# A change to a kernel

A Trainium2 kernel in raw Bass. Each change is traced through the code before it is run; then its result is given, and at the end why.

## The inputs

From the reference program:

~~~python
kernel_name = 'mk_gnn_preln_d2_gnn_r64_0b1a18'
~~~

The reference program's inputs, by name, type and shape:

~~~text
x: float32 [50000, 128]
src: int32 [12500]
dst: int32 [12500]
edge_attr_128: float32 [12500, 128]
edge_weight: float32 [12500]
L0_gnn_W_weight: float32 [128, 128]
L0_gnn_W_bias: float32 [128]
L1_gnn_W: float32 [4, 128, 128]
L1_gnn_We: float32 [4, 128, 128]
L1_gnn_att_src: float32 [4, 128]
L1_gnn_att_dst: float32 [4, 128]
L1_gnn_att_edge: float32 [4, 128]
L1_gnn_bias: float32 [4, 128]
L1_gnn_ln_gamma: float32 [4, 128]
L1_gnn_ln_beta: float32 [4, 128]
~~~

## The kernel

This version passes the check below. Parts that the changes do not touch are left out, as marked.

~~~python
import concourse.bass as bass
from concourse import mybir
from contextlib import ExitStack
F32 = mybir.dt.float32
I32 = mybir.dt.int32
BF16 = mybir.dt.bfloat16
ALU = mybir.AluOpType
ACT = mybir.ActivationFunctionType
AX = mybir.AxisListType
D = 128
N = 50000
E = 12500
L = 4
P = 125
C = E // P
Q = 4
# ... lines 17 to 24 stand in the diff
BIG = 1e30
NOWHERE = 1 << 23
SHARES = [8, 3, 3, 3, 3]
def gnn_kernel(nc, x, src, dst, ea, ew, w0, b0, wg, we, att_s, att_d, att_e, bg, gamma, beta, out):
    ctx = ExitStack()
    with ctx:
        ctx.enter_context(nc.allow_non_contiguous_dma(reason="a few hundred single elements, once"))
        def sb(name, shape, dt=F32):
            return ctx.enter_context(nc.sbuf_tensor(name, shape, dt))
        def sem(name):
            return ctx.enter_context(nc.semaphore(name))
        class Signal:
            def __init__(self, name):
                self.s, self.base = sem(name), 0
            def at(self, n):
                return self.s, self.base + n
        signals = {}
        def signal(*names):
            for n in names:
                if n not in signals:
                    signals[n] = Signal(n)
            got = [signals[n] for n in names]
            return got if len(got) > 1 else got[0]
        S = sb("S", [P, C, D])
        T = sb("T", [P, C, D])
        R = sb("R", [P, C + 1, D])
        X = R[:, 1:1 + 2 * DS * Q, :].rearrange("p (b r) f -> p b r f", b=2)
        YB = sb("Y", [D, DS, Q, D])
        Y = YB[0:P, :, :, :]
        XT = sb("XT", [D, NS, Q * P])
# ... lines 55 to 62 left out
        GC = sb("GC", [D, L])
        BC = sb("BC", [D, L])
        G3 = sb("G3", [P, D])
        B3 = sb("B3", [P, D])
# ... lines 67 to 76 left out
        keep, knext, rep, first, last, pen, penf, cont = (cols(n) for n in (
            "keep", "knext", "rep", "first", "last", "pen", "penf", "cont"))
        srcI, dstI, repI = (cols(n, I32) for n in ("srcI", "dstI", "repI"))
        wE, lg, ls, run, mx, tmp, alpha, aself, isq = (cols(n) for n in (
            "wE", "lg", "ls", "run", "mx", "tmp", "alpha", "aself", "isq"))
        AE = sb("AE", [P, C, L])
        AL = sb("AL", [P, C, L])
        INFO = sb("INFO", [P, C, 2])
        INFG = sb("INFG", [P, C, 2])
        SCS = sb("SCS", [P, C, 2])
        SCT = sb("SCT", [P, C, 2])
        st = sb("st", [P, 4, Q, 6])
        mv = sb("mv", [P, DS, Q, 2])
        rt = sb("rt", [P, DS, Q])
        nm = sb("nm", [P, DS, Q])
# ... lines 92 to 97 stand in the diff
        def tiles_of(bank):
            return bank[:, :].rearrange("p (a f) -> p a f", a=Q)
        PT, PZ = banks[0:4], [tiles_of(b) for b in banks[4:8]]
        DPT, DPZ = banks[0:3], [tiles_of(b) for b in banks[3:8]]
        info_t = nc.dram_tensor("info_t", [N, 2], F32, kind="Internal").ap()
        row_t = nc.dram_tensor("row_t", [E, D], F32, kind="Internal").ap()
# ... lines 104 to 111 stand in the diff
        class Chain:
            def __init__(self, dve, name, per=0):
                self.dve, self.done, self.per, self.n, self.base = dve, signal(name), per, 0, 0
            def turn(self, i):
                self.base, self.n = i * self.per, 0
            def add(self, ins):
                ins.then_inc(self.done.s, 1)
                self.n += 1
            def wait(self):
                self.dve.wait_ge(*self.done.at(self.base + self.n))
# ... lines 122 to 124 left out
            def end(self, total=None):
                self.done.base += self.base + self.n if total is None else total
# ... lines 127 to 131 left out
        def roots(v, s):
            return nc.scalar.activation(rt[:, s, :], v, ACT.Sqrt, bias=epsc[:, 0:1])
        def wide(v, n=Q):
            return v.unsqueeze(2).broadcast_to([P, n, D])
        def transposes(ps, tiles):
            for a, t in enumerate(tiles):
                ins = nc.tensor.transpose(ps[:, a * P:(a + 1) * P], t, ident[0:P, 0:P])
            return ins
        def products(pz, xt, w, bias):
# ... lines 141 to 148 left out
        def gather(pool, to, idx, table, rows, done):
            pool.indirect_dma_start(to, None, table, bass.IndirectOffsetOnAxis(ap=idx, axis=0),
                                    bounds_check=rows - 1, oob_is_err=False).then_inc(done, 16)
        def scatter(pool, table, idx, rows, frm, done):
            pool.indirect_dma_start(table, bass.IndirectOffsetOnAxis(ap=idx, axis=0), frm, None,
                                    bounds_check=rows - 1, oob_is_err=False).then_inc(done, 16)
# ... lines 155 to 189 left out
        with nc.Block() as block:
            @block.sync
            def _(sp):
                for a, b in ((WR, wg.rearrange("l k j -> k l j")), (WER, we.rearrange("l k j -> k l j")),
# ... lines 194 to 199 left out
                    sp.dma_start(a, b).then_inc(s_w, 16)
                dv = dst.rearrange("(p c) -> p c", p=P)
                sp.wait_ge(s_halo, 1)
                sp.dma_start(DH[:, 1:C + 1], dv).then_inc(s_meta, 16)
                sp.dma_start(DH[1:P, 0:1], dv[0:P - 1, C - 1:C]).then_inc(s_meta, 16)
                sp.dma_start(DH[0:P - 1, C + 1:C + 2], dv[1:P, 0:1]).then_inc(s_meta, 16)
                sp.dma_start(wE[:, :], ew.rearrange("(p c) -> p c", p=P)).then_inc(s_meta, 16)
                sp.dma_start(srcI[:, :], src.rearrange("(p c) -> p c", p=P)).then_inc(s_idx, 16)
                sp.dma_start(dstI[:, :], dv).then_inc(s_idx, 16)
                sp.wait_ge(s_bs, 1)
# ... lines 210 to 229 left out
            def _(pool):
# ... lines 231 to 240 left out
                nc.gpsimd.affine_select(out=MF[:, :], in_=MF[:, :], compare_op=ALU.is_gt, fill=0.0,
                                        base=0, pattern=[[1, P]], channel_multiplier=-1)
                nc.gpsimd.affine_select(out=MB[:, :], in_=MB[:, :], compare_op=ALU.is_gt, fill=0.0,
                                        base=0, pattern=[[-1, P]], channel_multiplier=1)
# ... lines 245 to 363 left out
        XSRC_EARLY = C // 2
        with nc.Block() as block:
# ... lines 366 to 370 left out
            def _(dve):
# ... lines 372 to 376 left out
                nc.vector.tensor_scalar(lg[:, :], run[:, :], 1.0, None, ALU.max).then_inc(s_degm, 1)
# ... lines 378 to 392 left out
            def _(pe):
# ... lines 394 to 396 left out
                def transpose(g):
                    if g >= 2:
                        pe.wait_ge(s_eac, g - 1)
                    transposes(PT[g % 2], [R[:, 1 + g * Q + a, :] for a in range(Q)]).then_inc(s_eaT, 1)
                transpose(0)
                for g in range(EG):
# ... lines 403 to 407 left out
                    for a in range(Q):
                        ins = nc.tensor.matmul(PZ[g % 2][0:P, 0, a * L:(a + 1) * L],
                                               XT[:, g % 2, a * P:(a + 1) * P], VE[:, :], start=True, stop=True)
# ... lines 411 to 414 left out
                                     stop=True).then_inc(seg.carried.s, 1)
            @block.scalar
            def _(act):
                act.wait_ge(s_degm, 1)
                nc.scalar.activation(ls[:, :], lg[:, :], ACT.Sqrt).then_inc(s_degr, 1)
                for g in range(EG):
                    act.wait_ge(s_eaT, g + 1)
                    if g >= 2:
# ... lines 423 to 647 stand in the diff
            def slot(t, u):
                for offset, op in (then if then and t >= HALF else ops):
                    if 0 <= t - offset < items:
                        op(t - offset, (u - offset) % NS)
            end = items + max(offset for offset, _ in ops)
            if unrolled:
                for t in range(end):
                    slot(t, t % NS)
                return
            head = -(-max(offset for offset, _ in ops) // NS) or 1
            for t in range(head * NS):
                slot(t, t % NS)
            parts = [(head, HALF // NS, ops), (HALF // NS, items // NS, then)] if then else [
                (head, items // NS, ops)]
            for first_turn, turns, part in parts:
# ... lines 663 to 686 left out
        class Norm:
# ... lines 688 to 696 left out
            def statistics(self, n, r):
                v = self.frm(n, r)
                take_wait(self.t + r % 2 * 2)
                for a in range(Q):
                    ins = nc.vector.bn_stats(self.st[:, r % 2, a, :], v[:, a, :])
                ins.then_inc(self.counted, 1)
            def aggregate(self, n, r):
                self.dve.wait_ge(self.counted, n + 1)
                take_wait(self.t + r % 2 * 2 + 1)
                for a in range(Q):
                    ins = nc.vector.bn_aggr(self.mv[:, r, a, :], self.st[:, r % 2, a, :])
                ins.then_inc(self.aggregated, 1)
            def root(self, act, n, r):
                act.wait_ge(self.aggregated, n + 1)
                nc.scalar.activation(self.rt[:, r, :], self.mv[:, r, :, 1], ACT.Sqrt,
                                     bias=epsc[:, 0:1]).then_inc(self.rooted, 1)
            def invert(self, n, r):
                self.dve.wait_ge(self.rooted, n + 1)
                nc.vector.reciprocal(self.rr[:, r, :], self.rt[:, r, :]).then_inc(self.inverted, 1)
            def scale(self, n, r):
                self.dve.wait_ge(self.inverted, n + 1)
                nc.vector.scalar_tensor_tensor(self.nm[:, r, :], self.mv[:, r, :, 0], -1.0, self.rr[:, r, :],
                                               ALU.mult, ALU.mult).then_inc(self.scaled, 1)
            def normal_scalar(self, act, n, r):
                act.wait_ge(self.scaled, n + 1)
                v, o = self.frm(n, r), self.to(n, r)
                for a in range(self.k):
                    ins = nc.scalar.activation(o[:, a, :], v[:, a, :], ACT.Identity,
                                               bias=self.nm[:, r, a:a + 1], scale=self.rr[:, r, a:a + 1])
# ... lines 726 to 734 left out
            def wait(self, eng, n):
                eng.wait_ge(self.by_scalar, n + 1)
                if self.k < Q:
                    eng.wait_ge(self.by_vector, n + 1)
        def carry_in(parts):
# ... lines 740 to 760 left out
            brought.base += 1
            copied.base += 1
            ended.base += parts - 1
        s_iscat = sem("info_scattered")
        s_igat = sem("info_gathered")
        def first_moves(pool, a, b):
            for m in range(a + XSRC_EARLY, b + XSRC_EARLY):
                step, c = divmod(m, C)
                if step == 0:
                    gather_x(pool, S, srcI, c, c + 1, s_xsrc)
                elif step == 1:
                    scatter(pool, info_t, repI[:, c:c + 1], N, INFO[:, c, :], s_iscat)
                elif step == 2:
                    gather_x(pool, T, dstI, c, c + 1, s_xdst)
                else:
# ... lines 776 to 782 stand in the diff
            sem("convS_" + n) for n in ("transposed", "xt_ready", "product_done", "message_ready",
                                        "bias_added", "slope_ready", "leaky_ready", "run_done", "x1_ready"))
        ln1 = Norm("convS_ln1", lambda n, r: group(S, n), lambda n, r: Y[:, r, :, :], 2, 0)
        ln2 = Norm("convS_ln2", lambda n, r: group(S, n), lambda n, r: group(S, n), 2, 1)
        def rows_free(eng, n):
            if not isinstance(n, int) or n >= NS:
                eng.wait_ge(x1_ready, n - (NS - 1))
        with nc.Block() as block:
            @block.tensor
            def _(pe):
                def transpose(n, r):
                    ln1.wait(pe, n)
                    transposes(PT[r], [Y[:, r, a, :] for a in range(Q)]).then_inc(t_done, 1)
                def product(n, r):
                    pe.wait_ge(xt_ready, n + 1)
                    products(PZ[r], XT[:, r, :], W0[:, :], None).then_inc(z_done, 1)
# ... lines 799 to 804 left out
            def _(act):
                act.wait_ge(s_alpha, 1)
                def copy_transposed(n, r):
                    act.wait_ge(t_done, n + 1)
                    nc.scalar.activation(XT[:, r, :], PT[r][:, 0:Q * P], ACT.Relu).then_inc(xt_ready, 1)
                def message(n, r):
                    act.wait_ge(z_done, n + 1)
                    for a in range(Q):
                        ins = nc.scalar.activation(column(R, n, a, 1), PZ[r][0:P, a, :], ACT.Copy,
                                                   scale=scalar_of(alpha, n, a))
                    ins.then_inc(m_ready, 1)
                def slope(n, r):
                    act.wait_ge(biased, n + 1)
                    nc.scalar.mul(Y[:, r, :, :], PZ[r][0:P, :, :], 0.01).then_inc(slope_ready, 1)
                def normalise_part(n, r):
                    rows_free(act, n)
                    ln1.normal_scalar(act, n, r)
# ... lines 822 to 826 left out
            def _(pool):
                def residual(n, r):
                    pool.wait_ge(leaky_ready, n + 1)
                    nc.gpsimd.tensor_tensor(group(S, n), group(S, n), Y[:, r, :, :], ALU.add).then_inc(x1_ready, 1)
                staggered(pool, G, [(0, residual)], unrolled=True)
            @block.vector
            def _(dve):
# ... lines 834 to 837 left out
                def run(a):
                    def step(n, r):
                        if a == 0:
                            dve.wait_ge(m_ready, n + 1)
                        if a or not isinstance(n, int) or n:
                            dve.wait_ge(run_done, n * Q + a)
                        run_on(n, a).then_inc(run_done, 1)
                    return step
                def normalise_part(n, r):
                    rows_free(dve, n)
                    ln1.normal_vector(n, r)
                def leak(n, r):
                    dve.wait_ge(slope_ready, n + 1)
# ... lines 851 to 859 left out
        carry_in(parts=1)
        t_done2, xt_ready2, z_done2, carried2, summed2, leaky_ready2, x1_ready2 = (
            sem("convT_" + n) for n in ("transposed", "xt_ready", "product_done", "carried_added", "sum_ready",
# ... lines 863 to 869 left out
        def rows_free2(eng, n):
            if not isinstance(n, int) or n >= NS:
                eng.wait_ge(x1_ready2, n - (NS - 1))
        with nc.Block() as block:
            @block.sync
            def _(sp):
                for i in range(STORES):
                    c0, c1 = i * STORE * Q, (i + 1) * STORE * Q
                    ln4.wait(sp, (i + 1) * STORE - 1)
                    dma2(sp, x1_v[:, c0:c1, :], R[:, c0 + 1:c1 + 1, :], s_x1)
                    dma2(sp, row_v[:, c0:c1, :], T[:, c0:c1, :], s_rows)
                sp.wait_ge(s_x1, 32 * STORES)
                sp.wait_ge(s_rows, 32 * STORES)
            @block.tensor
            def _(pe):
                def transpose(n, r):
                    ln3.wait(pe, n)
                    transposes(PT[r], [Y[:, r, a, :] for a in range(Q)]).then_inc(t_done2, 1)
                def product(n, r):
                    pe.wait_ge(xt_ready2, n + 1)
                    products(PZ[r], XT[:, r, :], W0[:, :], L).then_inc(z_done2, 1)
                staggered(pe, G, [(3, product), (2, transpose)])
            @block.scalar
            def _(act):
                def copy_transposed(n, r):
                    act.wait_ge(t_done2, n + 1)
                    nc.scalar.activation(XT[:, r, :], PT[r][:, 0:Q * P], ACT.Relu).then_inc(xt_ready2, 1)
                def normalise(n, r):
                    rows_free2(act, n)
                    ln3.normal_scalar(act, n, r)
# ... lines 900 to 931 left out
        s_refresh = sem("s_refreshed")
        def refresh(pool, a, b):
# ... lines 934 to 941 left out
        def attention(l):
            final = l == L - 1
            t_done, xt_ready, z_done, sq_ready, var_ready, rt_ready, copied, inverted, freed, scored = signal(
                "transposed", "xt_ready", "product_done", "squares_ready", "variance_ready", "root_ready",
                "message_copied", "root_inverted", "stream_freed", "scored")
            with nc.Block() as block:
                @block.tensor
                def _(pe):
                    def transpose(n, r):
                        buf, g = (S, T)[r % 2], n // 2
                        if n >= NS:
                            pe.wait_ge(*freed.at(n - NS + 1))
                        transposes(PT[r], [buf[:, g * Q + a, :] for a in range(Q)]).then_inc(t_done.s, 1)
                    def product(n, r):
                        pe.wait_ge(*xt_ready.at(n + 1))
                        if r % 2 == 0 and n >= NS:
                            pe.wait_ge(*copied.at(n - NS + 2))
                        products(PZ[r], XT[:, r, :], WC[:, l, :], l).then_inc(z_done.s, 1)
# ... lines 960 to 970 left out
                def _(act):
                    def copy_transposed(n, r):
                        act.wait_ge(*t_done.at(n + 1))
                        if l == 0:
                            ins = nc.scalar.activation(XT[:, r, :], PT[r][:, 0:Q * P], ACT.Relu)
                        else:
                            ins = nc.scalar.activation(XT[:, r, :], PT[r][:, 0:Q * P], ACT.Identity,
                                                       bias=BC[:, l - 1:l], scale=GC[:, l - 1:l])
                        ins.then_inc(xt_ready.s, 1)
# ... lines 980 to 987 left out
                    def root(n, r):
                        if r % 2 or final:
                            return
                        act.wait_ge(*var_ready.at(n + 2))
                        roots(ss[:, r, :], r).then_inc(rt_ready.s, 2)
                    staggered(act, 2 * G, [(3, root), (0, copy_transposed), (2, message)], unrolled=False)
                @block.vector
                def _(dve):
                    def measure(n, r):
# ... lines 997 to 1029 left out
                    def op(o, a, b, f):
                        ch.link(nc.vector.tensor_tensor(o[:, :], a, b, f))
# ... lines 1032 to 1070 left out
            with nc.Block() as block:
                @block.scalar
                def _(act):
                    def weigh(n, r):
                        for a in BOTH if not isinstance(n, int) or n < HALF else range(Q):
                            ins = nc.scalar.activation(column(R, n, a, 1), column(R, n, a, 1), ACT.Copy,
                                                       scale=scalar_of(alpha, n, a))
# ... lines 1078 to 1081 left out
                def _(dve):
# ... lines 1083 to 1095 left out
                    def run(n, r):
                        dve.wait_ge(*weighted.at(n + 1))
                        for a in range(Q):
                            step(n, a)
# ... lines 1100 to 1119 left out
            sum_ready, summed, rt_ready2, inverted2, scaled, t_ready = signal(
                "sum_ready", "sum_squares_summed", "root_ready", "root_inverted", "gamma_applied", "t_rows_final")
            with nc.Block() as block:
                @block.vector
                def _(dve):
                    def bring_in(carried):
                        def op(n, r):
                            for a in range(Q):
                                ins = nc.vector.scalar_tensor_tensor(
                                    column(T, n, a), carried[:, :], scalar_of(cont, n, a), column(T, n, a),
                                    ALU.mult, ALU.add)
                            ins.then_inc(sum_ready.s, 1)
                        return op
                    def rescale(n, r):
                        dve.wait_ge(*rt_ready2.at(n + 1))
                        nc.vector.reciprocal(rr[:, r, :], rt[:, r, :]).then_inc(inverted2.s, 1)
                        dve.wait_ge(*inverted2.at(n + 1))
                        tg = group(T, n)
                        if not final:
                            nc.vector.tensor_tensor(tg, tg, wide(rr[:, r, :]), ALU.mult).then_inc(t_ready.s, 1)
# ... lines 1140 to 1148 left out
                def _(act):
                    def square(n, r):
                        act.wait_ge(*sum_ready.at(n + 1))
                        for a in range(Q):
                            ins = nc.scalar.activation(Y[:, r, a, :], column(T, n, a), ACT.Square,
                                                       scale=D ** -0.5, accum_out=ss[:, r, a:a + 1])
                        ins.then_inc(summed.s, 1)
                    def root(n, r):
                        act.wait_ge(*summed.at(n + 1))
                        roots(ss[:, r, :], r).then_inc(rt_ready2.s, 1)
                    staggered(act, G, [(1, root), (0, square)])
                if final:
                    @block.gpsimd
                    def _(pool):
                        for c in range(C):
                            pool.wait_ge(*t_ready.at(c // Q + 1))
                            scatter(pool, out, repI[:, c:c + 1], N, T[:, c, :], s_out)
                        pool.wait_ge(s_out, 16 * C)
                else:
                    @block.sync
                    def _(sp):
                        for i in range(STORES):
                            c0, c1 = i * STORE * Q, (i + 1) * STORE * Q
                            sp.wait_ge(*t_ready.at((i + 1) * STORE))
                            dma2(sp, row_v[:, c0:c1, :], T[:, c0:c1, :], s_rows)
                        sp.wait_ge(s_rows, 32 * STORES * (l + 2))
            for sig in (sum_ready, summed, rt_ready2, inverted2, t_ready):
# ... lines 1176 to 1185 stand in the diff
def kernel(**inputs):
    import numpy as np
    import concourse.bacc as bacc
    from concourse.bass_utils import run_bass_kernel_spmd
    nc = bacc.Bacc("TRN2", target_bir_lowering=False, num_devices=1)
    arrays, args = {}, []
    for name in _INS:
        a = np.ascontiguousarray(inputs[name])
        arrays["in_" + name] = a
        args.append(nc.dram_tensor("in_" + name, a.shape, mybir.dt.from_np(a.dtype), kind="ExternalInput").ap())
    out = nc.dram_tensor("out_rows", (N, D), F32, kind="ExternalOutput").ap()
# ... lines 1197 to 1199 left out
~~~

## The check

Each version is built for the chip and then run in the instruction-level simulator with its race detector on. The run must end, and the outputs must be finite and agree with the reference within bounds. A version can fail by a data race, a semaphore race, a deadlock, NaN or inf, wrong values, a read of memory that it has not written, or a refusal by the build. The simulator fills memory that was never written with NaN and refuses most reads of bytes that still belong to an earlier tile.

## Change 1, to the kernel above

~~~diff
--- before.py
+++ after.py
@@ -17,8 +17,8 @@
 NS = 4
 HALF = C // Q // 2
 DS = 5
-ROUND = P * DS * Q
-ROUNDS = N // ROUND
+GROUPS = N // (P * Q)
+STEPS = 2 + L - 1
 SW = 64
 CORE = 112
 EPS = 1e-5
@@ -92,6 +92,10 @@
         epsc = sb("epsc", [P, 1])
         taken = sb("taken", [P, 8])
         rr = sb("rr", [P, DS, Q])
+        rtf = sb("rtf", [P, DS, Q])
+        rrf = sb("rrf", [P, DS, Q])
+        ssf = sb("ssf", [P, DS, Q])
+        FR = sb("FR", [P, 2, Q, D])
         ss = sb("ss", [P, DS, Q])
         car1 = sb("car1", [P, L])
         banks = [ctx.enter_context(nc.psum_tensor(f"bank{b}", [D, 512], F32)) for b in range(8)]
@@ -104,8 +108,8 @@
         x1_t = nc.dram_tensor("x1_t", [E, D], F32, kind="Internal").ap()
         row_v = row_t.rearrange("(p c) f -> p c f", p=P)
         x1_v = x1_t.rearrange("(p c) f -> p c f", p=P)
-        x_v = x.rearrange("(i p r) f -> i p r f", p=P, r=DS * Q)
-        out_v = out.rearrange("(i p r) f -> i p r f", p=P, r=DS * Q)
+        x_v = x.rearrange("(i p r) f -> i p r f", p=P, r=Q)
+        out_v = out.rearrange("(i p r) f -> i p r f", p=P, r=Q)
         def dma2(eng, dst_ap, src_ap, s):
             eng.dma_start(dst_ap[0:CORE], src_ap[0:CORE]).then_inc(s, 16)
             eng.dma_start(dst_ap[CORE:P], src_ap[CORE:P]).then_inc(s, 16)
@@ -423,225 +427,227 @@
                         act.wait_ge(s_aep, g - 1)
                     nc.scalar.activation(XT[:, g % 2, :], PT[g % 2][:, 0:Q * P], ACT.Copy).then_inc(s_eac, 1)
         segbox[0].end()
-        def dense(first_round, rounds, moves, move, arrive):
-            loaded = signal("x_loaded_0", "x_loaded_1")
-            stored = signal("out_stored_0", "out_stored_1")
-            (y_ready, y_part, scales_ready, beta_added, t_done, xt_ready, z_done, slope_ready, sq_ready,
-             var_ready, rt_ready, out_ready, summed, inverted, counted, leaked, joined, multiplied) = signal(
+        def in_rounds(groups):
+            return [(g, k) for r in range(0, groups, DS) for k in range(STEPS) for g in range(r, r + DS)]
+        def staircase(groups):
+            order = [None] * ((groups // DS * STEPS + DS - 1) * DS)
+            for g in range(groups):
+                for k in range(STEPS):
+                    order[((g // DS) * STEPS + k + g % DS) * DS + g % DS] = (g, k)
+            return order
+        def dense(first_group, groups, moves, move, arrive):
+            loaded = [[signal(f"x_loaded_{s}_{b}") for b in range(2)] for s in range(DS)]
+            stored = [[signal(f"out_stored_{s}_{b}") for b in range(2)] for s in range(DS)]
+            (y_ready, y_part, scales_ready, beta_added, t_done, xt_ready, z_done, leaked, sq_ready, var_ready,
+             rt_ready, inverted, counted, joined, summed, last_root, last_inverted, multiplied,
+             out_ready, sloped) = signal(
                 "rows_ready", "rows_ready_scalar", "scales_ready", "beta_added", "transposed", "xt_ready",
-                "product_done", "slope_ready", "squares_ready", "variance_ready", "root_ready", "out_ready",
-                "last_squares_summed", "root_inverted", "statistics_done", "leaky_done", "residual_added",
-                "gamma_multiplied")
-            STEPS = 2 + L - 1
-            K = STEPS * DS
-            ITEMS = K + DS
-            LN = 2 * DS
-            def slots(eng, ahead, behind, slot):
-                def turn(i, b):
-                    first, final = (isinstance(i, int) and i == 0), (isinstance(i, int) and i == rounds - 1)
-                    for n in range(-ahead if first else 0, ITEMS + (behind if final else 0)):
-                        def item(offset):
-                            m = n + offset
-                            if m < 0:
-                                return None if first else (i - 1, 1 - b, m + ITEMS)
-                            if m >= ITEMS:
-                                return None if final or m - ITEMS >= ITEMS else (i + 1, 1 - b, m - ITEMS)
-                            return i, b, m
-                        slot(item)
-                turn(0, 0)
-                if rounds > 3:
-                    with eng.Fori(0, (rounds - 2) // 2) as ii:
-                        turn(ii * 2 + 1, 1)
-                        turn(ii * 2 + 2, 0)
-                    rest = (rounds - 2) // 2 * 2 + 1
-                else:
-                    rest = 1
-                for i in range(rest, rounds):
-                    turn(i, i % 2)
+                "product_done", "leaky_done", "squares_ready", "variance_ready", "root_ready", "root_inverted",
+                "statistics_done", "residual_added", "last_squares_summed", "last_root_ready",
+                "last_root_inverted", "gamma_multiplied", "out_ready", "slope_ready")
+            order = in_rounds(groups)
+            visit = {q: v for q, v in enumerate(order) if v}
+            where = {v: q for q, v in visit.items()}
+            last = {where[g, STEPS - 1] + DS: g for g in range(groups)}
+            slots = range(-2, max(last) + 2)
+            def rank(positions):
+                return {q: n + 1 for n, q in enumerate(sorted(positions))}
+            nth = rank(visit)
+            nth_norm = rank(q for q, (g, k) in visit.items() if k < 2)
+            nth_first = rank(q for q, (g, k) in visit.items() if k == 0)
+            nth_join = rank(q for q, (g, k) in visit.items() if k == 1)
+            nth_square = rank(q for q, (g, k) in visit.items() if 0 < k < STEPS - 1)
+            nth_last = rank(last)
+            final = {g: nth_last[q] for q, g in last.items()}
+            def run(slot, ops):
+                for offset, op in ops:
+                    if slot + offset in visit:
+                        g, k = visit[slot + offset]
+                        op(slot + offset, g, k, g % DS)
+            def run_last(slot, ops):
+                for offset, op in ops:
+                    if slot + offset in last:
+                        g = last[slot + offset]
+                        op(slot + offset, g, g % DS)
+            def rows(g):
+                return X[:, g // DS % 2, g % DS * Q:(g % DS + 1) * Q, :]
             with nc.Block() as block:
                 @block.gpsimd
                 def _(pool):
-                    parts = rounds * DS
-                    for n in range(parts):
-                        i, s = divmod(n, DS)
-                        move(pool, moves * n // parts, moves * (n + 1) // parts)
-                        pool.wait_ge(*t_done.at(i * K + DS + s + 1))
-                        xs = X[:, i % 2, s * Q:(s + 1) * Q, :]
-                        nc.gpsimd.tensor_tensor(xs, xs, B3[:, :].unsqueeze(1).broadcast_to([P, Q, D]),
-                                                ALU.add).then_inc(beta_added.s, 1)
-                    for done, value in arrive:
-                        pool.wait_ge(done, value)
+                    done = 0
+                    added = 0
+                    for q in slots:
+                        upto = moves * max(q, 0) // (max(slots) - 8)
+                        upto = min(upto, moves)
+                        move(pool, done, upto)
+                        done = upto
+                        if q - 8 in visit and visit[q - 8][1] == 1:
+                            pool.wait_ge(*t_done.at(nth[q - 8]))
+                            xs = rows(visit[q - 8][0])
+                            nc.gpsimd.tensor_tensor(xs, xs, B3[:, :].unsqueeze(1).broadcast_to([P, Q, D]),
+                                                    ALU.add).then_inc(beta_added.s, 1)
+                    move(pool, done, moves)
+                    for at, value in arrive:
+                        pool.wait_ge(at, value)
                 @block.sync
                 def _(sp):
-                    for i in range(rounds + 2):
-                        if i >= 2:
-                            sp.wait_ge(*out_ready.at((i - 1) * DS))
-                            dma2(sp, out_v[first_round + i - 2], X[:, i % 2, :, :], stored[i % 2].s)
-                            sp.wait_ge(*stored[i % 2].at(32 * (i // 2)))
-                        if i < rounds:
-                            dma2(sp, X[:, i % 2, :, :], x_v[first_round + i], loaded[i % 2].s)
+                    for g in range(min(2 * DS, groups)):
+                        dma2(sp, rows(g), x_v[first_group + g], loaded[g % DS][g // DS % 2].s)
+                    before = None
+                    for q in sorted(last):
+                        g = last[q]
+                        sp.wait_ge(*out_ready.at(nth_last[q]))
+                        dma2(sp, out_v[first_group + g], rows(g), stored[g % DS][g // DS % 2].s)
+                        h, before = before, g
+                        if h is not None and h + 2 * DS < groups:
+                            sp.wait_ge(*stored[h % DS][h // DS % 2].at(32 * (h // (2 * DS) + 1)))
+                            dma2(sp, rows(h), x_v[first_group + h + 2 * DS], loaded[h % DS][h // DS % 2].s)
+                    for g in range(max(groups - 2 * DS, 0), groups):
+                        sp.wait_ge(*stored[g % DS][g // DS % 2].at(32 * (g // (2 * DS) + 1)))
                 @block.tensor
                 def _(pe):
-                    def product(i, b, n):
-                        if n >= K:
-                            return
-                        k, s = divmod(n, DS)
-                        pe.wait_ge(*xt_ready.at(i * K + (n + 1)))
+                    def product(q, g, k, s):
+                        pe.wait_ge(*xt_ready.at(nth[q]))
+                        if k == 0 and g >= DS:
+                            pe.wait_ge(*multiplied.at(final[g - DS]))
                         w, bias = (W0[:, :], L) if k == 0 else (WC[:, k - 1, :], k - 1)
-                        products(DPZ[s], XT[:, n % 4, :], w, bias).then_inc(z_done.s, 1)
-                    def transpose(i, b, n):
-                        if n >= K:
-                            return
-                        s = n % DS
-                        pe.wait_ge(*y_ready.at(i * K + (n + 1)))
-                        if n < LN:
-                            pe.wait_ge(*y_part.at(i * LN + (n + 1)))
-                        transposes(DPT[n % 3], [Y[:, s, a, :] for a in range(Q)]).then_inc(t_done.s, 1)
-                    def slot(item):
-                        for offset, op in ((-2, product), (0, transpose)):
-                            if item(offset):
-                                op(*item(offset))
-                    slots(pe, 0, 2, slot)
+                        products(DPZ[s], XT[:, q % 4, :], w, bias).then_inc(z_done.s, 1)
+                    def transpose(q, g, k, s):
+                        pe.wait_ge(*y_ready.at(nth[q]))
+                        if k < 2:
+                            pe.wait_ge(*y_part.at(nth_norm[q]))
+                        transposes(DPT[q % 3], [Y[:, s, a, :] for a in range(Q)]).then_inc(t_done.s, 1)
+                    for q in range(1, max(visit) + 4, 2):
+                        run(q, [(-3, product), (-2, product), (-1, transpose), (0, transpose)])
                 @block.scalar
                 def _(act):
-                    def root(i, b, n):
-                        k, s = divmod(n, DS)
-                        if k == STEPS:
-                            act.wait_ge(*summed.at(i * DS + (s + 1)))
-                        else:
-                            act.wait_ge(*var_ready.at(i * K + (n + 1)))
-                        roots(mv[:, s, :, 1] if k < 2 else ss[:, s, :], s).then_inc(rt_ready.s, 1)
-                    def copy_transposed(i, b, n):
-                        if n >= K:
-                            return
-                        k, s = divmod(n, DS)
-                        act.wait_ge(*t_done.at(i * K + (n + 1)))
-                        if k < 2:
-                            ins = nc.scalar.activation(XT[:, n % 4, :], DPT[n % 3][:, 0:Q * P], ACT.Relu)
-                        else:
-                            ins = nc.scalar.activation(XT[:, n % 4, :], DPT[n % 3][:, 0:Q * P], ACT.Identity,
-                                                       bias=BC[:, k - 2:k - 1], scale=GC[:, k - 2:k - 1])
-                        ins.then_inc(xt_ready.s, 1)
-                    def square(i, b, n):
-                        if n >= K:
-                            return
-                        k, s = divmod(n, DS)
-                        act.wait_ge(*z_done.at(i * K + (n + 1)))
+                    def square(q, g, k, s):
+                        act.wait_ge(*z_done.at(nth[q]))
                         if k == 0:
-                            nc.scalar.mul(Y[:, s, :, :], DPZ[s][0:P, :, :], 0.01).then_inc(slope_ready.s, 1)
+                            nc.scalar.mul(Y[:, s, :, :], DPZ[s][0:P, :, :], 0.01).then_inc(sloped.s, 1)
                         elif k == STEPS - 1:
                             for a in range(Q):
                                 ins = nc.scalar.activation(Y[:, s, a, :], DPZ[s][0:P, a, :], ACT.Square,
-                                                           scale=D ** -0.5, accum_out=ss[:, s, a:a + 1])
+                                                           scale=D ** -0.5, accum_out=ssf[:, s, a:a + 1])
                             ins.then_inc(summed.s, 1)
                         else:
                             nc.scalar.activation(Y[:, s, :, :], DPZ[s][0:P, :, :], ACT.Square,
                                                  scale=D ** -0.5).then_inc(sq_ready.s, 1)
-                    def normalise_part(i, b, n):
-                        if n >= LN:
+                    def root(q, g, k, s):
+                        act.wait_ge(*var_ready.at(nth[q]))
+                        roots(mv[:, s, :, 1] if k < 2 else ss[:, s, :], s).then_inc(rt_ready.s, 1)
+                    def root_last(q, g, s):
+                        act.wait_ge(*summed.at(nth_last[q]))
+                        nc.scalar.activation(rtf[:, s, :], ssf[:, s, :], ACT.Sqrt,
+                                             bias=epsc[:, 0:1]).then_inc(last_root.s, 1)
+                    def copy_transposed(q, g, k, s):
+                        act.wait_ge(*t_done.at(nth[q]))
+                        if k < 2:
+                            ins = nc.scalar.activation(XT[:, q % 4, :], DPT[q % 3][:, 0:Q * P], ACT.Relu)
+                        else:
+                            ins = nc.scalar.activation(XT[:, q % 4, :], DPT[q % 3][:, 0:Q * P], ACT.Identity,
+                                                       bias=BC[:, k - 2:k - 1], scale=GC[:, k - 2:k - 1])
+                        ins.then_inc(xt_ready.s, 1)
+                    def normalise_part(q, g, k, s):
+                        if k >= 2:
                             return
-                        k, s = divmod(n, DS)
-                        act.wait_ge(*scales_ready.at(i * LN + (n + 1)))
+                        act.wait_ge(*scales_ready.at(nth_norm[q]))
+                        if k == 0 and g >= DS:
+                            act.wait_ge(*last_root.at(final[g - DS]))
                         for a in range(ACT_TILES[k]):
-                            ins = nc.scalar.activation(Y[:, s, a, :], X[:, b, s * Q + a, :], ACT.Identity,
+                            ins = nc.scalar.activation(Y[:, s, a, :], rows(g)[:, a, :], ACT.Identity,
                                                        bias=nm[:, s, a:a + 1], scale=rr[:, s, a:a + 1])
                         ins.then_inc(y_part.s, 1)
-                    def slot(item):
-                        for offset, op in ((-3, square), (1, root), (-1, copy_transposed), (0, normalise_part)):
-                            if item(offset):
-                                op(*item(offset))
-                    slots(act, 1, 3, slot)
+                    for q in range(-2, max(last) + 2):
+                        run(q, [(-3, square)])
+                        run_last(q, [(1, root_last)])
+                        run(q, [(1, root), (-1, copy_transposed), (0, normalise_part)])
                 @block.vector
                 def _(dve):
-                    def rows(b, s):
-                        return X[:, b, s * Q:(s + 1) * Q, :]
-                    def statistics(b, n):
-                        s = n % DS
+                    def statistics(q, g):
                         take_wait(0)
                         for a in range(Q):
-                            ins = nc.vector.bn_stats(st[:, n % 2, a, :], rows(b, s)[:, a, :])
+                            ins = nc.vector.bn_stats(st[:, q % 2, a, :], rows(g)[:, a, :])
                         ins.then_inc(counted.s, 1)
-                    def begin(i, b, n):
-                        k, s = divmod(n, DS)
+                    def begin(q, g, k, s):
                         if k == 0:
-                            if s == 0:
-                                dve.wait_ge(*loaded[b].at((i - b) * 16 + 32))
-                            statistics(b, n)
+                            dve.wait_ge(*loaded[s][g // DS % 2].at(32 * (g // (2 * DS) + 1)))
+                            statistics(q, g)
                         elif k == 1:
-                            dve.wait_ge(*slope_ready.at(i * DS + (s + 1)))
+                            dve.wait_ge(*sloped.at(nth_first[where[g, 0]]))
                             nc.vector.tensor_tensor(Y[:, s, :, :], Y[:, s, :, :], DPZ[s][0:P, :, :],
                                                     ALU.max).then_inc(leaked.s, 1)
-                        elif k < STEPS:
-                            dve.wait_ge(*sq_ready.at(i * ((L - 1) * DS) + (n - LN + 1)))
+                        else:
+                            dve.wait_ge(*sq_ready.at(nth_square[where[g, k - 1]]))
                             nc.vector.tensor_reduce(ss[:, s, :], Y[:, s, :, :], AX.X,
                                                     ALU.add).then_inc(var_ready.s, 1)
-                    def join(i, b, n):
-                        k, s = divmod(n, DS)
+                    def join(q, g, k, s):
                         if k == 1:
-                            dve.wait_ge(*leaked.at(i * DS + (s + 1)))
-                            nc.vector.tensor_tensor(rows(b, s), rows(b, s), Y[:, s, :, :],
+                            dve.wait_ge(*leaked.at(nth_first[where[g, 0]]))
+                            nc.vector.tensor_tensor(rows(g), rows(g), Y[:, s, :, :],
                                                     ALU.add).then_inc(joined.s, 1)
-                    def measure(i, b, n):
-                        k, s = divmod(n, DS)
+                    def measure(q, g, k, s):
                         if k == 1:
-                            dve.wait_ge(*joined.at(i * DS + (s + 1)))
-                            statistics(b, n)
-                    def aggregate(i, b, n):
-                        if n < LN:
-                            dve.wait_ge(*counted.at(i * LN + (n + 1)))
+                            dve.wait_ge(*joined.at(nth_join[q]))
+                            statistics(q, g)
+                    def aggregate(q, g, k, s):
+                        if k < 2:
+                            dve.wait_ge(*counted.at(nth_norm[q]))
                             take_wait(1)
                             for a in range(Q):
-                                ins = nc.vector.bn_aggr(mv[:, n % DS, a, :], st[:, n % 2, a, :])
+                                ins = nc.vector.bn_aggr(mv[:, s, a, :], st[:, q % 2, a, :])
                             ins.then_inc(var_ready.s, 1)
-                    def invert(i, b, n):
-                        s = n % DS
-                        dve.wait_ge(*rt_ready.at(i * ITEMS + (n + 1)))
+                    def invert(q, g, k, s):
+                        dve.wait_ge(*rt_ready.at(nth[q]))
                         nc.vector.reciprocal(rr[:, s, :], rt[:, s, :]).then_inc(inverted.s, 1)
-                    def scale(i, b, n):
-                        s = n % DS
-                        if n < LN:
-                            dve.wait_ge(*inverted.at(i * ITEMS + (n + 1)))
+                    def scale(q, g, k, s):
+                        if k < 2:
+                            dve.wait_ge(*inverted.at(nth[q]))
                             nc.vector.scalar_tensor_tensor(nm[:, s, :], mv[:, s, :, 0], -1.0, rr[:, s, :], ALU.mult,
                                                            ALU.mult).then_inc(scales_ready.s, 1)
-                    def normalise(i, b, n):
-                        k, s = divmod(n, DS)
+                    def normalise(q, g, k, s):
                         if k < 2:
-                            dve.wait_ge(*scales_ready.at(i * LN + (n + 1)))
+                            dve.wait_ge(*scales_ready.at(nth_norm[q]))
                             for a in range(ACT_TILES[k], Q):
                                 ins = nc.vector.tensor_scalar(
-                                    Y[:, s, a, :], rows(b, s)[:, a, :], rr[:, s, a:a + 1], nm[:, s, a:a + 1],
+                                    Y[:, s, a, :], rows(g)[:, a, :], rr[:, s, a:a + 1], nm[:, s, a:a + 1],
                                     ALU.mult, ALU.add)
                             ins.then_inc(y_ready.s, 1)
                             return
-                        dve.wait_ge(*inverted.at(i * ITEMS + (n + 1)))
-                        if k < STEPS:
-                            nc.vector.tensor_tensor(Y[:, s, :, :], DPZ[s][0:P, :, :],
-                                                    wide(rr[:, s, :]), ALU.mult).then_inc(y_ready.s, 1)
-                            return
+                        dve.wait_ge(*inverted.at(nth[q]))
+                        nc.vector.tensor_tensor(Y[:, s, :, :], DPZ[s][0:P, :, :],
+                                                wide(rr[:, s, :]), ALU.mult).then_inc(y_ready.s, 1)
+                    def invert_last(q, g, s):
+                        dve.wait_ge(*last_root.at(nth_last[q]))
+                        nc.vector.reciprocal(rrf[:, s, :], rtf[:, s, :]).then_inc(last_inverted.s, 1)
+                    def multiply_last(q, g, s):
+                        dve.wait_ge(*last_inverted.at(nth_last[q]))
                         for a in range(Q):
                             ins = nc.vector.scalar_tensor_tensor(
-                                Y[:, s, a, :], DPZ[s][0:P, a, :], rr[:, s, a:a + 1], G3[:, :], ALU.mult, ALU.mult)
+                                FR[:, nth_last[q] % 2, a, :], DPZ[s][0:P, a, :], rrf[:, s, a:a + 1], G3[:, :],
+                                ALU.mult, ALU.mult)
                         ins.then_inc(multiplied.s, 1)
-                    def finish(i, b, n):
-                        k, s = divmod(n, DS)
-                        if k == STEPS:
-                            dve.wait_ge(*multiplied.at(i * DS + (s + 1)))
-                            dve.wait_ge(*beta_added.at(i * DS + (s + 1)))
-                            nc.vector.tensor_tensor(rows(b, s), rows(b, s), Y[:, s, :, :],
-                                                    ALU.add).then_inc(out_ready.s, 1)
-                    def slot(item):
-                        for offset, op in ((0, normalise), (-1, finish), (1, aggregate), (2, begin), (1, invert), (2, join), (1, scale), (2, measure)):
-                            if item(offset):
-                                op(*item(offset))
-                    slots(dve, 2, 1, slot)
-            for sig, each in ((y_ready, K), (t_done, K), (xt_ready, K), (z_done, K), (slope_ready, DS),
-                              (y_part, LN), (scales_ready, LN), (beta_added, DS), (summed, DS),
-                              (sq_ready, (L - 1) * DS), (var_ready, K), (rt_ready, ITEMS), (out_ready, DS),
-                              (inverted, ITEMS), (counted, LN), (leaked, DS), (joined, DS), (multiplied, DS)):
-                sig.base += each * rounds
-            for b in range(2):
-                loaded[b].base += 32 * ((rounds - b + 1) // 2)
-                stored[b].base += 32 * ((rounds - b + 1) // 2)
+                    def finish(q, g, s):
+                        dve.wait_ge(*multiplied.at(nth_last[q]))
+                        dve.wait_ge(*beta_added.at(nth_join[where[g, 1]]))
+                        nc.vector.tensor_tensor(rows(g), rows(g), FR[:, nth_last[q] % 2, :, :],
+                                                ALU.add).then_inc(out_ready.s, 1)
+                    for q in slots:
+                        run(q, [(0, normalise)])
+                        run_last(q, [(-1, finish), (0, multiply_last), (1, invert_last)])
+                        run(q, [(1, aggregate), (2, begin), (1, invert), (2, join), (1, scale), (2, measure)])
+            n = len(visit)
+            for sig, each in ((y_ready, n), (t_done, n), (xt_ready, n), (z_done, n), (leaked, groups),
+                              (y_part, 2 * groups), (scales_ready, 2 * groups), (beta_added, groups),
+                              (summed, groups), (sq_ready, (STEPS - 2) * groups), (var_ready, n), (rt_ready, n),
+                              (out_ready, groups), (inverted, n), (counted, 2 * groups), (joined, groups),
+                              (last_root, groups), (last_inverted, groups), (multiplied, groups), (sloped, groups)):
+                sig.base += each
+            for s in range(DS):
+                for b in range(2):
+                    uses = sum(1 for g in range(groups) if g % DS == s and g // DS % 2 == b)
+                    loaded[s][b].base += 32 * uses
+                    stored[s][b].base += 32 * uses
         G = C // Q
         BOTH = list(range(Q)) + list(range(HALF * Q, HALF * Q + Q))
         def staggered(eng, items, ops, unrolled=False, then=None):
@@ -776,7 +782,7 @@
                     if c == 0:
                         pool.wait_ge(s_iscat, 16 * C)
                     gather(pool, INFG[:, c, :], srcI[:, c:c + 1], info_t, N, s_igat)
-        dense(0, SHARES[0], 4 * C - XSRC_EARLY, first_moves,
+        dense(0, SHARES[0] * DS, 4 * C - XSRC_EARLY, first_moves,
               [(s_xsrc, 16 * C), (s_xdst, 16 * C), (s_igat, 16 * C)])
         s_alpha = sem("conv_alpha_ready")
         t_done, xt_ready, z_done, m_ready, biased, slope_ready, leaky_ready, run_done, x1_ready = (
@@ -1176,10 +1182,10 @@
                 sig.base += G
         done = SHARES[0]
         for l in range(L):
-            dense(done, SHARES[l + 1], C, refresh, [(s_refresh, 16 * C * (l + 1))])
+            dense(done * DS, SHARES[l + 1] * DS, C, refresh, [(s_refresh, 16 * C * (l + 1))])
             done += SHARES[l + 1]
             attention(l)
-        assert done == ROUNDS
+        assert done * DS == GROUPS
 _INS = ["x", "src", "dst", "edge_attr_128", "edge_weight", "L0_gnn_W_weight", "L0_gnn_W_bias", "L1_gnn_W",
         "L1_gnn_We", "L1_gnn_att_src", "L1_gnn_att_dst", "L1_gnn_att_edge", "L1_gnn_bias",
         "L1_gnn_ln_gamma", "L1_gnn_ln_beta"]
~~~

### Trace

**Step 1. The hunks.**
- Constants: `ROUND`/`ROUNDS` become `GROUPS = N // (P * Q)` = 100; `STEPS` = 5 becomes global.
- Buffers: `rtf`, `rrf`, `ssf` (80 bytes each per partition) and `FR` (4096 bytes).
- Views: `x_v`, `out_v` are cut with `r=Q`, so index i covers 500 rows.
- `dense`: fully unrolled over positions q. Load and store signals are per stream s and half b. The last scaling moves from its own step to slots shared with the next round. It touches `X`, `Y`, `XT`, DPT (banks 0-2), DPZ (banks 3-7) and all the signals.
- Calls: shares times `DS`, and the closing assert in groups.

**Step 2. Constants and views.** `SHARES` sums to 20, so the groups are 40, 15, 15, 15, 15 = 100 = `GROUPS`, and the assert holds. `x_v[first_group + g]` is [125, 4, 128], the shape of `rows(g)`. Load and store use the same mapping, and all arithmetic is per row, so the new row layout changes no value. The space total cannot be formed, and growth is about 4.3 KB. `staircase` is never called.

**Step 3. Positions.** `in_rounds` gives (g, k) position 25·(g//5) + 5k + s, so `nth[q]` = q + 1. `last` is `where[g, 4] + 5`, which equals `where[g+5, 0]`: group 0 ends at slot 25, where group 5 begins. For 40 groups, visits are 0..199, `last` reaches 204 and slots run -2..205. For 15 groups they are 0..74, 79 and -2..80. Final trips: `finish` of 204 falls in slot 205, `root_last` in 203, `square(199)` in 202. PE's last odd step is 201, with products 198 and 199; for 15 groups it is 77, with product 74. Nothing is cut off.

**Step 4. Counts against the base updates.** `sq_ready` rises at k = 1, 2, 3, giving 3 per group = `STEPS - 2`. `var_ready` rises twice in `aggregate` and three times in `begin`, giving 5 per group = n. `y_ready`, `rt_ready` and `inverted` rise once per visit. `y_part`, `scales_ready` and `counted` rise twice per group. `leaked`, `joined`, `sloped`, `summed` and the last-step signals rise once. All bases match, including those shared with `attention`. Is `var_ready` incremented in q order? Slot t issues `aggregate(t+1)` before `begin(t+2)`, so yes.

**Step 5. Loads and stores.** Groups 0..9 load first, one per (s, b). `begin` waits `32 * (g // (2 * DS) + 1)`: 32 for g = 4, 64 for g = 14. A load raises the semaphore by 32 through two DMAs, and the wait takes the full 32. The Trainium skill's DMA page warns of later DMAs filling an earlier wait. Here the reload of h + 10 follows `out_ready` of h, which follows `begin` of h, so that cannot happen. The reload also waits for `stored` of h, which closes the write over the store's read. At the end of a 15-group call, groups 5..14 are waited for, and 0..4 were already.

Can the delayed reload deadlock? Group 14's load follows `out_ready` of group 5, raised by `finish` at Vector slot 51; `begin` of 14 (position 54) is in slot 52. It is one slot tight, but ordered the right way. Other s have more room.

**Step 6. PE pairs.** Step 3 runs products 0, 1 and then transposes 2, 3; step 5 runs products 2, 3 and then transposes 4, 5. Transpose q overwrites DPT[q % 3], last read by `copy_transposed(q-3)`. For odd q, product(q-3) has waited for that `xt_ready`; for even q, product(q-2) or (q-1) has waited for a later one. There is no bank conflict. `copy_transposed(q)` rewrites XT[q % 4], read by product(q-4). ACT slot q + 1 begins with `square(q-2)`, and the wait for `z_done` of q - 4 came two slots earlier. That is closed.

Does pairing make a cycle? An even product j follows transpose(j+1), which needs `y_ready(j+1)` from Vector slot j + 1 and `y_part(j+1)` from ACT slot j + 1. The first consumer is `square(j)` in ACT slot j + 3. Vector's earliest need is `begin(j+5)` in slot j + 3. Both are later. Transposes (p-1, p) need `xt_ready(p-2)` from ACT slot p - 1, whose `root(p)` needs Vector's slot p - 1 or p - 2. Those depend on `square(p-5)` and `square(p-4)`, already issued as products. No cycle.

**Step 7. The overlap, Vector and ACT.** Slot 25 on Vector: `normalise(25)` for group 5, `finish` of last 24 (none), `multiply_last` of group 0, `invert_last(26)`, and so on.

Does `normalise(25)` overwrite Y[:, 0] while ACT's final square of group 0 still writes it? `invert_last(25)` ran in slot 24 after `last_root.wait`, and `root_last` waits `summed`. The square is complete. ACT's own tiles wait `last_root.at(final[g - DS])`. Both writers are ordered.

Does `root(25)` clobber a value the last step needs? The last step now uses `rtf`, `rrf`, `ssf`, each written by `root_last`, `invert_last` and the `accum_out` square before its read, with waits between. Their next writes are 25 slots later. For `rtf`, that write follows `summed` of g + 5, whose products follow `multiplied` of g. Closed.

Does the `invert_last(q+1)` wait, ahead of `aggregate(q+1)`, block ACT? ACT slot q runs `square(q-3)` and `root_last(q+1)` before `root(q+1)`, so `last_root` comes first. It needs `summed` from slot q - 1. No cycle.

**Step 8. DPZ banks.** `multiply_last` reads DPZ[s] after the square ended. The next writer, `product` with k == 0 and g ≥ 5, waits `multiplied.at(final[g - DS])`. For position 25 that is Vector slot 25, which needs nothing from product 25. No collision and no hang.

**Step 9. FR.** `FR[:, nth_last[q] % 2]`: group 0 uses half 1, group 1 half 0. In slot 26, `finish` of group 0 reads half 1 after `multiplied`, then group 1 writes half 0. Half 1 is rewritten in slot 27, after that read. All accesses are Vector's, strict FIFO by the Trainium skill, and a next op does not start before the pipe empties; the read-after-write that this does not protect has its `multiplied` wait. Operands are legal: one PSUM input, `G3` in SBUF, a [P, 1] scalar.

**Step 10. Remaining buffers.** `mv`: `aggregate(q+5)` comes after `invert(q)` waited for the root that read it. `rr` and `nm`: `invert(q+5)` waits `rt_ready(q+5)`, issued on ACT after `normalise_part(q)`. `st[q % 2]`: `aggregate(q)` in slot q - 1 precedes `statistics(q+2)` in slot q. `join` rewrites `rows(g)` after `sloped`, later on ACT than its k = 0 read.

**Step 11. Pool.** `beta_added` for position j runs in Pool slot j + 8 after `t_done`, so both normalise readers are done. The last, j = 184, falls at 192, inside 205. `finish` waits for its rank. Moves reach `moves` by q = 197 (72 for 15 groups), and the trailing call is empty. `refresh`'s body is left out; it gets the same total range.

**Step 12. Weighing.** No fault was found. The riskiest access is the next round's write of Y[:, s] beside the last square and `multiply_last`; `invert_last`'s wait on `last_root` and the product's wait on `multiplied` close it. The unseen space total and semaphore total (18 more) leave a small risk of refusal. The forecast is a pass.

Verdict before the run: it passes the check (chance of passing: 84 in 100).

### Result

The version passed the check. It also gave the right result on a Trainium2 chip.

## Why change 1 passed

A near version deadlocked:

~~~text
DeadlockException: Deadlock detected!
simulate(): machine quiescent with 56 timeline(s) still parked — deadlock:
  core 0 I-1072: parked on SemWait { wait: SyncWait { sync_type: semaphore, id: 155, ant_name: Some("transposed"), wait_mode: sem_ge_imm, wait_value: Some(31), wait_reg: None }, receive_overhead_ns: 35 }
  core 0 I-2017: parked on SemWait { wait: SyncWait { sync_type: semaphore, id: 169, ant_name: Some("out_ready"), wait_mode: sem_ge_imm, wait_value: Some(1), wait_reg: None }, receive_overhead_ns: 0 }
[cut]
~~~

From that version to this one:

~~~diff
--- before.py
+++ after.py
@@ -560,7 +560,7 @@
                         ins.then_inc(y_part.s, 1)
                     for q in range(-2, max(last) + 2):
-                        run(q, [(-3, square), (1, root)])
+                        run(q, [(-3, square)])
                         run_last(q, [(1, root_last)])
-                        run(q, [(-1, copy_transposed), (0, normalise_part)])
+                        run(q, [(1, root), (-1, copy_transposed), (0, normalise_part)])
                 @block.vector
                 def _(dve):
~~~

The tight place is the order inside ACT's slot. Vector's slot q runs `(1, invert_last)` in `run_last` before `(1, aggregate)`, so for position 25 it waits `last_root` before it can raise `var_ready` by `aggregate(25)`. ACT must therefore issue `root_last` before `root(25)`, which waits that `var_ready`. The passing text does so: `run_last(q, [(1, root_last)])` stands before `run(q, [(1, root), ...])`.

The near version had `(1, root)` beside `square`, ahead of `root_last`. In slot 24 ACT then waits for `aggregate(25)`, Vector waits for `root_last(25)`, and each stands behind the other's wait. The code gives the order of the waits, and each engine works through its own queue in program order.

The message fits but is cut and does not name that pair. `out_ready` waiting for 1 is the store queue before the first `finish`. `transposed` waiting for 31 is likely Pool at group 5, k = 1, position 30, whose transpose cannot come while position 25 is stuck. Buffer order across the overlap is held by `last_root`, `multiplied` and the separate `rtf`, `rrf`, `ssf`, `FR`.

The trace in hindsight. The forecast was right. Step 7 decided it: "ACT slot q runs `square(q-3)` and `root_last(q+1)` before `root(q+1)`" is exactly the order that the near version lacked. Step 12 ranked the Y[:, s] write as riskiest, although the deadlock order of step 7 was the closer call. Its sentence also ties `multiply_last` and the product's wait on `multiplied` to Y[:, s]: `multiply_last` reads DPZ[s] and writes FR, so that wait guards DPZ[s], not Y[:, s].

Step 9 overstates a page: "a next op does not start before the pipe empties". The Vector engine page adds that a next op that is not held starts earlier. The half-1 rewrite in slot 27 stands on the later `last_inverted` wait, after `finish` of slot 26 in the same queue.

The result settles the doubts over space and the 18 more semaphores. Step 11 left `refresh`'s body open; the pass covers it too.

To carry over. When a pipelined step is moved to share a slot with the next round, list for each engine the order of its waits within one slot and check that no pair of engines waits on an increment queued behind the other's wait.
